# A change to a kernel

A Trainium2 kernel in raw Bass. Each change is traced through the code before it is run; then its result is given, and at the end why.

## The inputs

The reference program's inputs, by name, type and shape:

~~~text
dense_ctx: float32 [1024, 16]
ids: int32 [1024, 32]
tbl_0: float32 [1000, 16]
tbl_1: float32 [1250, 16]
tbl_2: float32 [1000, 16]
tbl_3: float32 [125000, 16]
tbl_4: float32 [1250, 16]
tbl_5: float32 [125000, 16]
tbl_6: float32 [1000, 16]
tbl_7: float32 [1250, 16]
tbl_8: float32 [1250, 16]
tbl_9: float32 [125000, 16]
tbl_10: float32 [12500, 16]
tbl_11: float32 [12500, 16]
tbl_12: float32 [125000, 16]
tbl_13: float32 [1250, 16]
tbl_14: float32 [125000, 16]
tbl_15: float32 [125000, 16]
tbl_16: float32 [12500, 16]
tbl_17: float32 [1250, 16]
tbl_18: float32 [1000, 16]
tbl_19: float32 [12500, 16]
tbl_20: float32 [12500, 16]
tbl_21: float32 [1250, 16]
tbl_22: float32 [1000, 16]
tbl_23: float32 [1250, 16]
tbl_24: float32 [1000, 16]
tbl_25: float32 [1250, 16]
tbl_26: float32 [1000, 16]
tbl_27: float32 [1250, 16]
tbl_28: float32 [12500, 16]
tbl_29: float32 [1250, 16]
tbl_30: float32 [1000, 16]
tbl_31: float32 [1250, 16]
W_top1: float32 [208, 512]
b_top1: float32 [512]
W_top2: float32 [512, 256]
b_top2: float32 [256]
W_top3: float32 [256, 1]
L0_rec_W0: float32 [32, 32, 64]
L0_rec_W1: float32 [32, 64, 64]
L0_rec_W2: float32 [32, 64, 64]
~~~

## The kernel

This version passes the check below.

~~~python
from contextlib import ExitStack
import numpy as np
import concourse.bass as bass
from concourse import mybir
F32 = mybir.dt.float32
BF16 = mybir.dt.bfloat16
I32 = mybir.dt.int32
ALU = mybir.AluOpType
ACT = mybir.ActivationFunctionType
AX_X = mybir.AxisListType.X
B, M, D = 1024, 32, 16
H = 64
P = 128
NT = B // P
SIDES, BLOCKS, ROWS = 2, 2, 32
COLS = D * ROWS
WIDE = BLOCKS * COLS
TILES = M * H // P
TILES0 = 16 * M // P
F1, F2 = 512, 256
NCTX = 16
PARTS = 3
ZIN = 3 * H
K3 = H + NCTX
A, Bs = 0, 1
POOL_TILES = (4, 9, 14)
DMA_TILES = (1, 3, 5, 7, 9, 11, 13, 15)
PE_TILES = [t for t in range(TILES) if t not in DMA_TILES]
COPIES = 4
PITCH = WIDE + 1024 + 64
SLOTS, POOL_SLOTS = 3, 2
EARLY = 20
PHASES = [(0, A), (0, Bs), (1, A), (1, Bs), (2, A), (2, Bs)]
STEPS = {0: TILES0, 1: TILES, 2: TILES}
def phase_start(layer, side):
    return sum(STEPS[l] for l, s in PHASES[: PHASES.index((layer, side))])
STEPS_PER_TILE = sum(STEPS[l] for l, _ in PHASES)
POOL_Z_PER_TILE = 4 * len(POOL_TILES)
DVE_Z_PER_TILE = STEPS_PER_TILE - POOL_Z_PER_TILE
ROTS_PER_TILE = SIDES * TILES0
def pairs(kind, side):
    return [(kind, side, t, c) for t in PE_TILES for c in range(BLOCKS)]
def make_units(first, last):
    at = {}
    def put(units, layer, side, step, per_step, quiet=3):
        steps = [(l, s, t) for l, s in PHASES for t in range(STEPS[l]) if t >= quiet]
        start = steps.index((layer, side, step))
        for n, u in enumerate(units):
            at.setdefault(steps[start + int(n / per_step)], []).append(u)
    if first:
        put(pairs("x0", A)[:4], 0, Bs, TILES0 - 1, 4, quiet=0)
        put(pairs("x0", A)[4:] + pairs("x0", Bs), 1, A, 0, 1.2, quiet=0)
    else:
        put(pairs("x0", Bs), 1, A, 3, 1)
        put([("h1", 0), ("h1", 1)], 1, A, 3, 1)
        put([("h2",)], 1, A, 7, 1)
        put([("y",)], 1, A, 11, 1)
    if not last:
        prepare = [("T", 0), ("T", 1)] + [("rep", s, c) for s in range(SIDES) for c in range(BLOCKS)]
        if first:
            put(prepare, 2, A, 3, 1.5)
            put(pairs("x0_next", A), 2, A, 7, 1)
        else:
            put(prepare, 1, Bs, 10, 1)
            put(pairs("x0_next", A), 2, A, 3, 0.8)
    return at
def events(first, last):
    at = make_units(first, last)
    out = []
    rots = {(A, 0): (A, 2), (A, 1): (A, 3), (A, 2): (Bs, 0), (A, 3): (Bs, 1), (Bs, 0): (Bs, 2), (Bs, 1): (Bs, 3)}
    for layer, side in PHASES:
        for step in range(STEPS[layer]):
            if layer == 0 and (side, step) in rots:
                out.append(("rot", *rots[side, step], False))
            out.append(("step", layer, side, step))
            out += [("unit", u) for u in at.get((layer, side, step), [])]
            if (layer, side, step) == (2, Bs, TILES - 2) and not last:
                out += [("rot", A, 0, True), ("rot", A, 1, True)]
        out.append(("end", layer, side))
    return out
def units_of(first, last):
    return [e[1] for e in events(first, last) if e[0] == "unit"]
PROLOGUE = [("T", 0), ("T", 1)] + [("rep", s, c) for s in range(SIDES) for c in range(BLOCKS)]
EPILOGUE = [("h1", 0), ("h1", 1), ("h2",), ("y",)]
UNITS_FIRST, UNITS_TILE, UNITS_LAST = (len(units_of(*x)) for x in ((True, False), (False, False), (False, True)))
assert not (len(PROLOGUE) % 2 or UNITS_FIRST % 2 or UNITS_TILE % 2 or UNITS_LAST % 2)
assert units_of(True, False)[-BLOCKS * len(PE_TILES):] == units_of(False, False)[-BLOCKS * len(PE_TILES):] == pairs("x0_next", A)
def units_before(i, first):
    return len(PROLOGUE) if first else i * UNITS_TILE + (len(PROLOGUE) + UNITS_FIRST - UNITS_TILE)
def x0_units(i, first, side, t):
    if first or side == Bs:
        return units_before(i, first) + (units_of(first, False).index(("x0", side, t, BLOCKS - 1)) + 1)
    return units_before(i, first) + (BLOCKS * (PE_TILES.index(t) + 1) - BLOCKS * len(PE_TILES))
def dve_steps():
    return [(l, s, t) for l, s in PHASES for t in range(STEPS[l]) if l == 0 or t not in POOL_TILES]
def pool_steps():
    return [(l, s, t) for l, s in PHASES if l for t in POOL_TILES]
def z_after(i, layer, side, t):
    return i * DVE_Z_PER_TILE + (dve_steps().index((layer, side, t)) + 1)
def reuse_wait(steps, n, slots, i):
    l, s, t = steps[n - slots]
    done = phase_start(l, s) + t + 1
    if n >= slots:
        return i * STEPS_PER_TILE + done
    if isinstance(i, int) and i == 0:
        return None
    return i * STEPS_PER_TILE + (done - STEPS_PER_TILE)
RED_PER_TILE = 8
RED_X1 = {A: 1, Bs: 2}
RED_X2 = {A: 3, Bs: 6}
RED_X3A = 5
def build(nc, ids, ctx_t, tables, sel, ident, w0a, w0b, w0d, w1, w2, wt1, bt1, wt2, bt2, wt3, out):
    with ExitStack() as stack:
        def sb(name, shape, dt=F32):
            return stack.enter_context(nc.sbuf_tensor(name, shape, dt))
        def sem(name):
            return stack.enter_context(nc.semaphore(name))
        sel_sb = sb("sel_sb", [PARTS * M, TILES + 1 + TILES0, P], BF16)
        ident_sb = sb("ident_sb", [P, P], BF16)
        w0_sb = sb("w0_sb", [P, TILES0, H])
        w0d_sb = sb("w0d_sb", [2 * M, H])
        w1_sb = sb("w1_sb", [P, TILES, H])
        w2_sb = sb("w2_sb", [P, TILES, H])
        wt1_sb = sb("wt1_sb", [P, 2, F1])
        wt2_sb = sb("wt2_sb", [P, F1 // P, F2])
        wt3_sb = sb("wt3_sb", [P, F2 // P])
        bt1_sb = sb("bt1_sb", [P, F1 // P])
        bt2_sb = sb("bt2_sb", [P, F2 // P])
        ones = sb("ones", [P, 1])
        idx = sb("idx", [P, M], I32)
        emb = sb("emb", [P, M, D])
        parts = sb("parts", [P, D, PARTS, M], BF16)
        x0t = sb("x0t", [PARTS * M, SIDES * WIDE], BF16)
        x0rep = sb("x0rep", [P, SIDES, TILES, WIDE])
        x0four = sb("x0four", [P, SIDES, WIDE])
        squares = sb("squares", [SIDES * M, WIDE])
        xk_copy = sb("xk_copy", [P, SIDES, WIDE])
        z = sb("z", [P, SLOTS, WIDE])
        z_pool = sb("z_pool", [P, POOL_SLOTS, WIDE])
        x3 = sb("x3", [P, COLS])
        in12 = sb("in12", [P, P])
        in3 = sb("in3", [K3, P])
        h1 = sb("h1", [P, F1 // P, P])
        h2 = sb("h2", [P, F2 // P, P])
        y_sb = sb("y_sb", [1, P])
        w0b_sb = z[:, 0, 0:TILES0 * H].rearrange("p (t k) -> p t k", t=TILES0)
        xk = stack.enter_context(nc.psum_tensor("xk", [P, SIDES, WIDE], F32))
        acc = stack.enter_context(nc.psum_tensor("acc", [P, SIDES, COLS], F32))
        stage = stack.enter_context(nc.psum_tensor("stage", [P, 2, COLS], F32))
        const_in = sem("const_in")
        w0_in = sem("w0_in")
        w_in = sem("w_in")
        idx_in = sem("idx_in")
        ctx_in = sem("ctx_in")
        gathered = sem("gathered")
        ones_set = sem("ones_set")
        x0_saved = [sem(f"x0_saved{side}") for side in range(SIDES)]
        x0_loaded = [{t: sem(f"x0_loaded{side}_{t}") for t in DMA_TILES} for side in range(SIDES)]
        split = sem("split")
        w0_ready = sem("w0_ready")
        unit_ready = sem("unit_ready")
        unit_taken = sem("unit_taken")
        rot_ready = sem("rot_ready")
        z_ready = sem("z_ready")
        z_pool_ready = sem("z_pool_ready")
        step_done = sem("step_done")
        xk_ready = sem("xk_ready")
        xk_copied = sem("xk_copied")
        x3_ready = sem("x3_ready")
        reduced = sem("reduced")
        y_out = sem("y_out")
        x0_dram = nc.dram_tensor("x0_dram", (SIDES, COPIES, M, PITCH), F32).ap()
        block = stack.enter_context(nc.Block())
        def wait_x0(eng, i, first, side, t):
            if t in DMA_TILES:
                eng.wait_ge(x0_loaded[side][t], i * 32 + 32)
            else:
                eng.wait_ge(unit_taken, x0_units(i, first, side, t))
        def over_tiles(eng, body, tail=1):
            body(0, True, False, False)
            with eng.Fori(1, NT - tail) as i:
                body(i, False, False, False)
            for i in range(NT - tail, NT):
                body(i, False, i == NT - 1, i == NT - 2)
        @block.sync
        def _(sp):
            sp.sem_inc(y_out, 16)
            sp.dma_start(idx[:], ids[0:P, :]).then_inc(idx_in, 16)
            sp.dma_start(sel_sb[:], sel).then_inc(const_in, 16)
            sp.dma_start(ident_sb[:], ident).then_inc(const_in, 16)
            sp.dma_start(w0_sb[:], w0a).then_inc(w0_in, 16)
            sp.dma_start(w0b_sb, w0b).then_inc(w0_in, 16)
            for s in range(SIDES):
                sp.dma_start(w0d_sb[s * M:(s + 1) * M, :], w0d).then_inc(w_in, 16)
            sp.dma_start(w1_sb[:], w1).then_inc(w_in, 16)
            sp.dma_start(w2_sb[:], w2).then_inc(w_in, 16)
            sp.dma_start(wt1_sb[:, 0, :], wt1[0:P, :]).then_inc(w_in, 16)
            sp.dma_start(wt1_sb[0:K3, 1, :], wt1[P:P + K3, :]).then_inc(w_in, 16)
            sp.dma_start(wt2_sb[:], wt2.rearrange("(t p) n -> p t n", p=P)).then_inc(w_in, 16)
            sp.dma_start(wt3_sb[:], wt3).then_inc(w_in, 16)
            sp.dma_start(bt1_sb[:], bt1).then_inc(w_in, 16)
            sp.dma_start(bt2_sb[:], bt2).then_inc(w_in, 16)
            sp.wait_ge(gathered, 16 * M)
            sp.dma_start(idx[:], ids[P:2 * P, :]).then_inc(idx_in, 16)
            def save_x0(side):
                sp.dma_start(x0_dram[side, :, :, 0:WIDE].rearrange("r m n -> (r m) n"),
                             x0four[:, side, :]).then_inc(x0_saved[side], 16)
            def load_x0(side, t):
                for j in range(P // H):
                    sp.dma_start(x0rep[j * H:(j + 1) * H, side, t, :],
                                 x0_dram[side, :, 2 * t + j, 0:WIDE].unsqueeze(1).to_broadcast(
                                     [COPIES, H // COPIES, WIDE])).then_inc(x0_loaded[side][t], 16)
            sp.wait_ge(unit_taken, len(PROLOGUE))
            for side in range(SIDES):
                save_x0(side)
            for side in range(SIDES):
                sp.wait_ge(x0_saved[side], 16)
                for t in DMA_TILES:
                    load_x0(side, t)
            def body(i, first, last, before_last):
                units = units_of(first, last)
                if not first:
                    sp.wait_ge(unit_ready, units_before(i, first) + (units.index(("h1", 1)) + 1))
                sp.dma_start(in3[H:K3, :], ctx_t[:, bass.ds(i * P, P)]).then_inc(ctx_in, 16)
                if not first:
                    sp.wait_ge(unit_taken, units_before(i, first) + (units.index(("y",)) + 1))
                    sp.dma_start(out[bass.ds(i - 1, 1), :], y_sb[:]).then_inc(y_out, 16)
                if not last and not before_last:
                    sp.wait_ge(gathered, i * (16 * M) + 32 * M)
                    sp.dma_start(idx[:], ids[bass.ds(i * P + 2 * P, P), :]).then_inc(idx_in, 16)
                if not last:
                    def value(v):
                        return v if isinstance(i, int) else sp.to_reg(v)
                    for side in range(SIDES):
                        used = value(i * STEPS_PER_TILE + (phase_start(1, side) + TILES))
                        filled = value(units_before(i, first) + (units.index(("rep", side, 1)) + 1))
                        sp.wait_ge(step_done, used)
                        sp.wait_ge(unit_taken, filled)
                        save_x0(side)
                    for side in range(SIDES):
                        for n, t in enumerate(DMA_TILES):
                            saved = value(i * 16 + 32)
                            used = value(i * STEPS_PER_TILE + (phase_start(2, side) + t + 1))
                            if n == 0:
                                sp.wait_ge(x0_saved[side], saved)
                            sp.wait_ge(step_done, used)
                            load_x0(side, t)
            over_tiles(sp, body, tail=2)
            sp.wait_ge(unit_taken, units_before(NT - 1, False) + UNITS_LAST + len(EPILOGUE))
            sp.dma_start(out[NT - 1:NT, :], y_sb[:]).then_inc(y_out, 16)
            sp.wait_ge(y_out, 16 * NT + 16)
        @block.gpsimd
        def _(pool):
            def gathers(tables_now):
                for m in tables_now:
                    pool.indirect_dma_start(
                        out=emb[:, m, :], out_offset=None, in_=tables[m],
                        in_offset=bass.IndirectOffsetOnAxis(ap=idx[:, m:m + 1], axis=0),
                    ).then_inc(gathered, 16)
            def split_parts(j):
                one = ones[:, 0:1].unsqueeze(2).to_broadcast([P, M, D])
                part = [parts[:, :, n, :].rearrange("p d m -> p m d") for n in range(PARTS)]
                pool.wait_ge(gathered, j * (16 * M) + 16 * M)
                pool.tensor_mul(part[0], emb[:], one).then_inc(split, 1)
                pool.wait_ge(split, j * 4 + 1)
                pool.tensor_sub(emb[:], emb[:], part[0]).then_inc(split, 1)
                pool.wait_ge(split, j * 4 + 2)
                pool.tensor_mul(part[1], emb[:], one).then_inc(split, 1)
                pool.wait_ge(split, j * 4 + 3)
                pool.tensor_sub(part[2], emb[:], part[1]).then_inc(split, 1)
            pool.memset(ones[:], 1.0).then_inc(ones_set, 1)
            pool.wait_ge(ones_set, 1)
            pool.wait_ge(idx_in, 16)
            gathers(range(M))
            split_parts(0)
            pool.wait_ge(split, 4)
            pool.wait_ge(idx_in, 32)
            gathers(range(EARLY))
            def body(i, first, last, before_last):
                units = units_of(first, last)
                steps = pool_steps()
                def product(n):
                    layer, side, t = steps[n]
                    if layer == 1:
                        wait_x0(pool, i, first, side, t)
                    pool.wait_ge(xk_copied, i * 4 + PHASES.index((layer, side)) - 1)
                    used = reuse_wait(steps, n, POOL_SLOTS, i)
                    if used is not None:
                        pool.wait_ge(step_done, used)
                    pool.tensor_mul(z_pool[:, n % POOL_SLOTS, :], x0rep[:, side, t, :],
                                    xk_copy[:, side, :]).then_inc(z_pool_ready, 1)
                if not last:
                    gathers(range(EARLY, EARLY + 8))
                product(0)
                if not last:
                    gathers(range(EARLY + 8, EARLY + 10))
                product(1)
                if not last:
                    gathers(range(EARLY + 10, M))
                product(2)
                if not last:
                    pool.wait_ge(unit_ready, units_before(i, first))
                    split_parts(i + 1)
                    if not before_last:
                        pool.wait_ge(split, i * 4 + 8)
                        pool.wait_ge(idx_in, i * 16 + 48)
                done = 0
                for n in range(3, POOL_Z_PER_TILE):
                    product(n)
                    if not last and not before_last:
                        more = EARLY * (n - 2) // (POOL_Z_PER_TILE - 3)
                        gathers(range(done, more))
                        done = more
            over_tiles(pool, body, tail=2)
        @block.tensor
        def _(pe):
            def spread(dst, w, at):
                for h in range(2):
                    mm = pe.matmul(dst[h * H:(h + 1) * H, :], sel_sb[:, w, h * H:(h + 1) * H],
                                   x0t[:, at:at + COLS], start=True, stop=True)
                return mm
            def make(u, n):
                bank = stage[:, n % 2, :]
                if u[0] == "T":
                    bank = bank.bitcast(BF16)
                    for k in range(D // 2):
                        d = u[1] * (D // 2) + k
                        last = pe.transpose(bank[0:PARTS * M, k * P:(k + 1) * P],
                                            parts[:, d, :, :].rearrange("p a m -> p (a m)"), ident_sb[:])
                elif u[0] in ("rep", "x0", "x0_next"):
                    w = TILES if u[0] == "rep" else u[2]
                    side, c = u[1], u[-1]
                    at = (side * BLOCKS + c) * COLS
                    last = spread(bank, w, at)
                elif u[0] == "h1":
                    for m in range(2 * u[1], 2 * u[1] + 2):
                        o = bank[:, (m % 2) * P:(m % 2 + 1) * P]
                        pe.matmul(o, wt1_sb[:, 0, m * P:(m + 1) * P], in12[:], start=True, stop=False)
                        last = pe.matmul(o, wt1_sb[0:K3, 1, m * P:(m + 1) * P], in3[:], start=False, stop=True)
                elif u[0] == "h2":
                    for m in range(F2 // P):
                        for k in range(F1 // P):
                            last = pe.matmul(bank[:, m * P:(m + 1) * P], wt2_sb[:, k, m * P:(m + 1) * P],
                                             h1[:, k, :], start=(k == 0), stop=(k == F1 // P - 1))
                else:
                    for k in range(F2 // P):
                        last = pe.matmul(bank[0:1, 0:P], wt3_sb[:, k:k + 1], h2[:, k, :],
                                         start=(k == 0), stop=(k == F2 // P - 1))
                last.then_inc(unit_ready, 1)
            def rotate(side, t):
                dst = stage if t % 2 else xk[:, side, :].rearrange("p (c n) -> p c n", c=BLOCKS)
                for c in range(BLOCKS):
                    at = (side * BLOCKS + c) * COLS
                    mm = spread(dst[:, c, :], TILES + 1 + t, at)
                mm.then_inc(rot_ready, 1)
            pe.wait_ge(const_in, 32)
            for n, u in enumerate(PROLOGUE):
                if u == ("T", 0):
                    pe.wait_ge(split, 4)
                if n >= 2:
                    pe.wait_ge(unit_taken, n - 1 if n > 2 else 2)
                make(u, n)
            rotate(A, 0)
            pe.wait_ge(unit_taken, len(PROLOGUE))
            rotate(A, 1)
            pe.wait_ge(w0_ready, 1)
            pe.wait_ge(w_in, 16 * 10)
            def body(i, first, last, before_last):
                units = units_of(first, last)
                base = units_before(i, first)
                n = 0
                pool_n = 0
                for e in events(first, last):
                    if e[0] == "rot":
                        _, side, t, following = e
                        if following and t == 0:
                            pe.wait_ge(reduced, i * RED_PER_TILE + RED_X2[A])
                        elif following:
                            pe.wait_ge(unit_taken, base + len(units))
                        elif (side, t) == (Bs, 0):
                            if not first:
                                pe.wait_ge(reduced, i * RED_PER_TILE + (RED_X2[Bs] - RED_PER_TILE))
                        else:
                            pe.wait_ge(z_ready, z_after(i, 0, *((side, t - 2) if t >= 2 else (A, 3))))
                        rotate(side, t)
                    elif e[0] == "unit":
                        u = e[1]
                        if n >= 2:
                            pe.wait_ge(unit_taken, base + (n - 1))
                        if u == ("T", 0):
                            pe.wait_ge(split, i * 4 + 8)
                        if u == ("rep", 0, 0):
                            pe.wait_ge(unit_taken, base + (units.index(("T", 1)) + 1))
                        if u == ("h1", 0):
                            pe.wait_ge(reduced, i * RED_PER_TILE)
                            pe.wait_ge(ctx_in, i * 16)
                        if u[0] == "h2":
                            pe.wait_ge(unit_taken, base + (units.index(("h1", 1)) + 1))
                        if u[0] == "y":
                            pe.wait_ge(unit_taken, base + (units.index(("h2",)) + 1))
                        make(u, n)
                        n += 1
                    elif e[0] == "step":
                        _, layer, side, t = e
                        w = {0: w0_sb, 1: w1_sb, 2: w2_sb}[layer]
                        if layer == 0 and t == 0:
                            if not first:
                                pe.wait_ge(x3_ready, i * 2 + (side - 1))
                            for c in range(BLOCKS):
                                pe.matmul(acc[c * H:(c + 1) * H, side, :], w0d_sb[side * M:(side + 1) * M, :],
                                          squares[side * M:(side + 1) * M, c * COLS:(c + 1) * COLS],
                                          start=True, stop=False)
                        if layer and t in POOL_TILES:
                            src = z_pool[:, pool_n % POOL_SLOTS, :]
                            pool_n += 1
                            pe.wait_ge(z_pool_ready, i * POOL_Z_PER_TILE + pool_n)
                        else:
                            src = z[:, dve_steps().index((layer, side, t)) % SLOTS, :]
                            pe.wait_ge(z_ready, z_after(i, layer, side, t))
                        for c in range(BLOCKS):
                            mm = pe.matmul(acc[c * H:(c + 1) * H, side, :], w[:, t, :],
                                           src[:, c * COLS:(c + 1) * COLS],
                                           start=(layer > 0 and t == 0), stop=(t == STEPS[layer] - 1))
                        mm.then_inc(step_done, 1)
            over_tiles(pe, body)
            taken = units_before(NT - 1, False) + UNITS_LAST
            pe.wait_ge(reduced, NT * RED_PER_TILE)
            pe.wait_ge(ctx_in, NT * 16)
            for n, u in enumerate(EPILOGUE):
                pe.wait_ge(unit_taken, taken + (n if n >= 2 else 0))
                make(u, n)
        @block.scalar
        def _(act):
            def take(u, bank_n, ready, i):
                bank = stage[:, bank_n % 2, :]
                act.wait_ge(unit_ready, ready)
                if u[0] == "T":
                    src = bank.bitcast(BF16)[0:PARTS * M, :].rearrange("p (d q b) -> p d q b", q=SIDES * BLOCKS, b=ROWS)
                    dst = x0t[:, :].rearrange("p (q d b) -> p d q b", q=SIDES * BLOCKS, b=ROWS)
                    half = D // 2
                    op = act.activation(dst[:, u[1] * half:(u[1] + 1) * half], src, ACT.Copy)
                elif u[0] == "rep":
                    _, side, c = u
                    act.activation(x0four[:, side, c * COLS:(c + 1) * COLS], bank, ACT.Copy)
                    op = act.activation(squares[side * M:(side + 1) * M, c * COLS:(c + 1) * COLS],
                                        bank[side * M:(side + 1) * M, :], ACT.Square)
                elif u[0] in ("x0", "x0_next"):
                    _, side, t, c = u
                    op = act.activation(x0rep[:, side, t, c * COLS:(c + 1) * COLS], bank, ACT.Copy)
                elif u[0] == "h1":
                    for m in range(2 * u[1], 2 * u[1] + 2):
                        op = act.activation(h1[:, m, :], bank[:, (m % 2) * P:(m % 2 + 1) * P], ACT.Relu,
                                            bias=bt1_sb[:, m:m + 1])
                elif u[0] == "h2":
                    for m in range(F2 // P):
                        op = act.activation(h2[:, m, :], bank[:, m * P:(m + 1) * P], ACT.Relu,
                                            bias=bt2_sb[:, m:m + 1])
                else:
                    act.wait_ge(y_out, i * 16)
                    op = act.activation(y_sb[:], bank[0:1, 0:P], ACT.Copy)
                op.then_inc(unit_taken, 1)
            for n, u in enumerate(PROLOGUE):
                take(u, n, n + 1, None)
            def body(i, first, last, before_last):
                units = units_of(first, last)
                n = 0
                for e in events(first, last):
                    if e[0] == "unit":
                        if e[1] == ("h1", 0):
                            act.wait_ge(w_in, 16 * 10)
                        take(e[1], n, units_before(i, first) + (n + 1), i)
                        n += 1
                    elif e[0] == "end":
                        _, layer, side = e
                        act.wait_ge(step_done, i * STEPS_PER_TILE + (phase_start(layer, side) + STEPS[layer]))
                        if layer == 2:
                            if side == Bs:
                                act.wait_ge(reduced, i * RED_PER_TILE + RED_X3A)
                            elif not first:
                                act.wait_ge(reduced, i * RED_PER_TILE)
                            act.activation(x3[:], acc[:, side, :], ACT.Relu).then_inc(x3_ready, 1)
                            continue
                        if layer == 1:
                            act.wait_ge(reduced, i * RED_PER_TILE + RED_X1[side])
                        elif not first:
                            act.wait_ge(reduced, i * RED_PER_TILE + (RED_X2[side] - RED_PER_TILE))
                        for c in range(BLOCKS):
                            for half in range(2):
                                op = act.activation(xk[half * H:(half + 1) * H, side, c * COLS:(c + 1) * COLS],
                                                    acc[c * H:(c + 1) * H, side, :], ACT.Relu)
                        op.then_inc(xk_ready, 1)
                        ph = PHASES.index((layer, side)) + 1
                        act.wait_ge(xk_ready, i * 4 + ph)
                        act.activation(xk_copy[:, side, :], xk[:, side, :], ACT.Copy).then_inc(xk_copied, 1)
            over_tiles(act, body)
            for n, u in enumerate(EPILOGUE):
                take(u, n, units_before(NT - 1, False) + UNITS_LAST + n + 1, NT)
        @block.vector
        def _(dve):
            dve.wait_ge(w0_in, 32)
            dve.tensor_add(w0_sb[:, 0:TILES0 - 1, :], w0_sb[:, 0:TILES0 - 1, :], w0b_sb[:, 0:TILES0 - 1, :])
            dve.tensor_add(w0_sb[0:P - M, TILES0 - 1, :], w0_sb[0:P - M, TILES0 - 1, :],
                           w0b_sb[0:P - M, TILES0 - 1, :]).then_inc(w0_ready, 1)
            dve.wait_ge(w0_ready, 1)
            def sum_12(layer, side):
                lo = (layer - 1) * H
                src = xk[lo:lo + H, side, :].rearrange("p (c d b) -> p c b d", c=BLOCKS, d=D)
                dst = in12[lo:lo + H, side * BLOCKS * ROWS:(side + 1) * BLOCKS * ROWS].rearrange(
                    "p (c b) -> p c b", c=BLOCKS)
                dve.tensor_reduce(dst, src, AX_X, ALU.add).then_inc(reduced, 1)
            def sum_3(side, count):
                dve.wait_ge(x3_ready, count)
                for c in range(BLOCKS):
                    at = (side * BLOCKS + c) * ROWS
                    dve.tensor_reduce(in3[0:H, at:at + ROWS],
                                      x3[c * H:(c + 1) * H, :].rearrange("p (d b) -> p b d", d=D),
                                      AX_X, ALU.add).then_inc(reduced, 1)
            def body(i, first, last, before_last):
                units = units_of(first, last)
                for n, (layer, side, t) in enumerate(dve_steps()):
                    used = reuse_wait(dve_steps(), n, SLOTS, i)
                    if used is not None:
                        dve.wait_ge(step_done, used)
                    if layer == 0:
                        dve.wait_ge(rot_ready, i * ROTS_PER_TILE + (side * TILES0 + t + 1))
                        if (side, t) == (A, 0):
                            if first:
                                dve.wait_ge(unit_taken, len(PROLOGUE))
                            else:
                                dve.wait_ge(unit_taken, x0_units(i, first, A, 0))
                        src = stage if t % 2 else xk[:, side, :].rearrange("p (c n) -> p c n", c=BLOCKS)
                        dve.tensor_mul(z[:, n % SLOTS, :].rearrange("p (c n) -> p c n", c=BLOCKS), src[:, :, :],
                                       x0four[:, side, :].rearrange("p (c n) -> p c n", c=BLOCKS)
                                       ).then_inc(z_ready, 1)
                    else:
                        if layer == 1:
                            wait_x0(dve, i, first, side, t)
                        if t == 0:
                            dve.wait_ge(xk_copied, i * 4 + PHASES.index((layer, side)) - 1)
                        dve.tensor_mul(z[:, n % SLOTS, :], xk[:, side, :], x0rep[:, side, t, :]).then_inc(z_ready, 1)
                    if (layer, side, t) == (0, Bs, 1) and not first:
                        sum_3(Bs, i * 2)
                    if (layer, t) == (1, 10):
                        if side == A and not first:
                            dve.wait_ge(unit_ready, units_before(i, first) + (units.index(("h1", 1)) + 1))
                        sum_12(1, side)
                    if (layer, side, t) == (2, A, 6) or (layer, side, t) == (2, Bs, 8):
                        sum_12(2, side)
                    if (layer, side, t) == (2, Bs, 5):
                        sum_3(A, i * 2 + 1)
            over_tiles(dve, body)
            sum_3(Bs, 2 * NT)
def kernel(**inputs):
    import ml_dtypes
    import concourse.bacc as bacc
    from concourse.bass_utils import run_bass_kernel_spmd
    f = {k: np.asarray(v) for k, v in inputs.items()}
    row = np.arange(M)
    pick = np.zeros((M, TILES + 1 + TILES0, P), np.float32)
    for p in range(P):
        for t in range(TILES):
            pick[2 * t + p // H, t, p] = 1
        pick[p % M, TILES, p] = 1
        for t in range(TILES0):
            pick[(p + 4 * t + p // M + 1) % M, TILES + 1 + t, p] = 1
    sel = np.concatenate([pick] * PARTS).astype(ml_dtypes.bfloat16)
    s = 4 * np.arange(TILES0)[:, None, None] + np.arange(4)[None, :, None] + 1
    there = (row + s) % M
    here = np.broadcast_to(row, there.shape)
    w0 = f["L0_rec_W0"]
    as_w0 = lambda w: np.ascontiguousarray(w.reshape(TILES0, P, H).transpose(1, 0, 2))
    as_w = lambda w: np.ascontiguousarray(w.reshape(TILES, P, H).transpose(1, 0, 2))
    arrays = {
        "ids": f["ids"],
        "ctx_t": np.ascontiguousarray(f["dense_ctx"].T),
        **{f"tbl_{m}": f[f"tbl_{m}"] for m in range(M)},
        "sel": sel,
        "ident": np.eye(P, dtype=ml_dtypes.bfloat16),
        "w0a": as_w0(w0[here, there]),
        "w0b": as_w0(w0[there, here]),
        "w0d": np.ascontiguousarray(w0[row, row]),
        "w1": as_w(f["L0_rec_W1"]),
        "w2": as_w(f["L0_rec_W2"]),
        "wt1": f["W_top1"],
        "bt1": np.ascontiguousarray(f["b_top1"].reshape(F1 // P, P).T),
        "wt2": f["W_top2"],
        "bt2": np.ascontiguousarray(f["b_top2"].reshape(F2 // P, P).T),
        "wt3": np.ascontiguousarray(f["W_top3"].reshape(F2 // P, P).T),
    }
    nc = bacc.Bacc("TRN2", target_bir_lowering=False, num_devices=1)
    ap = {n: nc.dram_tensor(n, a.shape, mybir.dt.from_np(a.dtype), kind="ExternalInput").ap()
          for n, a in arrays.items()}
    out = nc.dram_tensor("y", (NT, P), F32, kind="ExternalOutput").ap()
    build(nc, ap["ids"], ap["ctx_t"], [ap[f"tbl_{m}"] for m in range(M)], ap["sel"], ap["ident"], ap["w0a"],
          ap["w0b"], ap["w0d"], ap["w1"], ap["w2"], ap["wt1"], ap["bt1"], ap["wt2"], ap["bt2"], ap["wt3"], out)
    r = run_bass_kernel_spmd(nc, [arrays], core_ids=[0])
    return r.results[0]["y"].reshape(B, 1)
~~~

## The check

Each version is built for the chip and then run in the instruction-level simulator with its race detector on. The run must end, and the outputs must be finite and agree with the reference within bounds. A version can fail by a data race, a semaphore race, a deadlock, NaN or inf, wrong values, a read of memory that it has not written, or a refusal by the build. The simulator fills memory that was never written with NaN and refuses most reads of bytes that still belong to an earlier tile. The race detector takes semaphore waits and drains, with what follows from them, as order. Queue order serves between TensorE's matmuls and transposes, except in the row-tile case below; on another engine it does not order a compute instruction's write after an earlier compute instruction's read, whatever the distance. It also counts as data races, when nothing orders them, two engines on one PSUM bank and 32-partition quadrant, reads included; two matmuls from different row tiles of one tiling mode into one bank and quadrant; and two Pool instructions in which different Q7 cores both read or both write the same 16 partitions, the cores being counted from each operand's start partition. A wait on an engine's compute instruction covers its earlier compute instructions. Most reads of SBUF or PSUM bytes last written under another tensor's name are refused, padding included.

## Change 1, to the kernel above

~~~diff
--- before.py
+++ after.py
@@ -23,8 +23,8 @@
 ZIN = 3 * H
 K3 = H + NCTX
 A, Bs = 0, 1
-POOL_TILES = (4, 9, 14)
-DMA_TILES = (1, 3, 5, 7, 9, 11, 13, 15)
+POOL_TILES = {(1, 0): (4, 9, 14), (1, 1): (3, 7, 11, 14), (2, 0): (3, 7, 11, 14), (2, 1): (4, 9, 14)}
+DMA_TILES = (1, 3, 5, 6, 7, 9, 10, 11, 13, 15)
 PE_TILES = [t for t in range(TILES) if t not in DMA_TILES]
 COPIES = 4
 PITCH = WIDE + 1024 + 64
@@ -35,7 +35,7 @@
 def phase_start(layer, side):
     return sum(STEPS[l] for l, s in PHASES[: PHASES.index((layer, side))])
 STEPS_PER_TILE = sum(STEPS[l] for l, _ in PHASES)
-POOL_Z_PER_TILE = 4 * len(POOL_TILES)
+POOL_Z_PER_TILE = sum(len(tiles) for tiles in POOL_TILES.values())
 DVE_Z_PER_TILE = STEPS_PER_TILE - POOL_Z_PER_TILE
 ROTS_PER_TILE = SIDES * TILES0
 def pairs(kind, side):
@@ -92,23 +92,32 @@
         return units_before(i, first) + (units_of(first, False).index(("x0", side, t, BLOCKS - 1)) + 1)
     return units_before(i, first) + (BLOCKS * (PE_TILES.index(t) + 1) - BLOCKS * len(PE_TILES))
 def dve_steps():
-    return [(l, s, t) for l, s in PHASES for t in range(STEPS[l]) if l == 0 or t not in POOL_TILES]
+    return [(l, s, t) for l, s in PHASES for t in range(STEPS[l]) if t not in POOL_TILES.get((l, s), ())]
 def pool_steps():
-    return [(l, s, t) for l, s in PHASES if l for t in POOL_TILES]
+    return [(l, s, t) for l, s in PHASES for t in POOL_TILES.get((l, s), ())]
 def z_after(i, layer, side, t):
     return i * DVE_Z_PER_TILE + (dve_steps().index((layer, side, t)) + 1)
-def reuse_wait(steps, n, slots, i):
-    l, s, t = steps[n - slots]
+def slots_of(count, slots):
+    turn = [n % slots for n in range(count)]
+    if turn[-1] == 0:
+        turn[-1] = 1
+    return turn
+def reuse_wait(steps, n, turn, i):
+    back = next(b for b in range(1, len(steps)) if turn[n - b] == turn[n])
+    l, s, t = steps[n - back]
     done = phase_start(l, s) + t + 1
-    if n >= slots:
+    if n >= back:
         return i * STEPS_PER_TILE + done
     if isinstance(i, int) and i == 0:
         return None
     return i * STEPS_PER_TILE + (done - STEPS_PER_TILE)
-RED_PER_TILE = 8
-RED_X1 = {A: 1, Bs: 2}
-RED_X2 = {A: 3, Bs: 6}
-RED_X3A = 5
+DVE_TURN = slots_of(DVE_Z_PER_TILE, SLOTS)
+POOL_TURN = slots_of(POOL_Z_PER_TILE, POOL_SLOTS)
+SUM_AT = {(0, A): (0, A, 2), (0, Bs): (1, A, 1), (1, A): (1, A, 7), (1, Bs): (1, Bs, 6), (2, A): (2, A, 6), (2, Bs): (2, Bs, 6)}
+INPUTS_AT = {(0, A): [(2, Bs)], (1, A): [(0, A), (0, Bs)], (1, Bs): [(1, A)], (2, A): [(1, Bs)], (2, Bs): [(2, A)]}
+SUM_AT = {at: PHASES[n - 1] for n, at in enumerate(SUM_AT.values())}
+def outputs_before(i, layer, side):
+    return i * len(PHASES) + PHASES.index((layer, side))
 def build(nc, ids, ctx_t, tables, sel, ident, w0a, w0b, w0d, w1, w2, wt1, bt1, wt2, bt2, wt3, out):
     with ExitStack() as stack:
         def sb(name, shape, dt=F32):
@@ -137,7 +146,8 @@
         xk_copy = sb("xk_copy", [P, SIDES, WIDE])
         z = sb("z", [P, SLOTS, WIDE])
         z_pool = sb("z_pool", [P, POOL_SLOTS, WIDE])
-        x3 = sb("x3", [P, COLS])
+        layer_out = sb("layer_out", [P, COLS])
+        row_sums = sb("row_sums", [P, len(PHASES), ROWS])
         in12 = sb("in12", [P, P])
         in3 = sb("in3", [K3, P])
         h1 = sb("h1", [P, F1 // P, P])
@@ -166,8 +176,9 @@
         step_done = sem("step_done")
         xk_ready = sem("xk_ready")
         xk_copied = sem("xk_copied")
-        x3_ready = sem("x3_ready")
+        layer_out_ready = sem("layer_out_ready")
         reduced = sem("reduced")
+        inputs_in = sem("inputs_in")
         y_out = sem("y_out")
         x0_dram = nc.dram_tensor("x0_dram", (SIDES, COPIES, M, PITCH), F32).ap()
         block = stack.enter_context(nc.Block())
@@ -284,10 +295,10 @@
                     if layer == 1:
                         wait_x0(pool, i, first, side, t)
                     pool.wait_ge(xk_copied, i * 4 + PHASES.index((layer, side)) - 1)
-                    used = reuse_wait(steps, n, POOL_SLOTS, i)
+                    used = reuse_wait(steps, n, POOL_TURN, i)
                     if used is not None:
                         pool.wait_ge(step_done, used)
-                    pool.tensor_mul(z_pool[:, n % POOL_SLOTS, :], x0rep[:, side, t, :],
+                    pool.tensor_mul(z_pool[:, POOL_TURN[n], :], x0rep[:, side, t, :],
                                     xk_copy[:, side, :]).then_inc(z_pool_ready, 1)
                 if not last:
                     gathers(range(EARLY, EARLY + 8))
@@ -374,13 +385,10 @@
                     if e[0] == "rot":
                         _, side, t, following = e
                         if following and t == 0:
-                            pe.wait_ge(reduced, i * RED_PER_TILE + RED_X2[A])
+                            pass
                         elif following:
                             pe.wait_ge(unit_taken, base + len(units))
-                        elif (side, t) == (Bs, 0):
-                            if not first:
-                                pe.wait_ge(reduced, i * RED_PER_TILE + (RED_X2[Bs] - RED_PER_TILE))
-                        else:
+                        elif (side, t) != (Bs, 0):
                             pe.wait_ge(z_ready, z_after(i, 0, *((side, t - 2) if t >= 2 else (A, 3))))
                         rotate(side, t)
                     elif e[0] == "unit":
@@ -392,7 +400,7 @@
                         if u == ("rep", 0, 0):
                             pe.wait_ge(unit_taken, base + (units.index(("T", 1)) + 1))
                         if u == ("h1", 0):
-                            pe.wait_ge(reduced, i * RED_PER_TILE)
+                            pe.wait_ge(inputs_in, i * len(INPUTS_AT))
                             pe.wait_ge(ctx_in, i * 16)
                         if u[0] == "h2":
                             pe.wait_ge(unit_taken, base + (units.index(("h1", 1)) + 1))
@@ -403,19 +411,20 @@
                     elif e[0] == "step":
                         _, layer, side, t = e
                         w = {0: w0_sb, 1: w1_sb, 2: w2_sb}[layer]
+                        if t == 0 and not (first and layer == 0):
+                            pe.wait_ge(layer_out_ready, outputs_before(i, (layer + 2) % 3, side) +
+                                       (1 if layer else 1 - len(PHASES)))
                         if layer == 0 and t == 0:
-                            if not first:
-                                pe.wait_ge(x3_ready, i * 2 + (side - 1))
                             for c in range(BLOCKS):
                                 pe.matmul(acc[c * H:(c + 1) * H, side, :], w0d_sb[side * M:(side + 1) * M, :],
                                           squares[side * M:(side + 1) * M, c * COLS:(c + 1) * COLS],
                                           start=True, stop=False)
-                        if layer and t in POOL_TILES:
-                            src = z_pool[:, pool_n % POOL_SLOTS, :]
+                        if t in POOL_TILES.get((layer, side), ()):
+                            src = z_pool[:, POOL_TURN[pool_n], :]
                             pool_n += 1
                             pe.wait_ge(z_pool_ready, i * POOL_Z_PER_TILE + pool_n)
                         else:
-                            src = z[:, dve_steps().index((layer, side, t)) % SLOTS, :]
+                            src = z[:, DVE_TURN[dve_steps().index((layer, side, t))], :]
                             pe.wait_ge(z_ready, z_after(i, layer, side, t))
                         for c in range(BLOCKS):
                             mm = pe.matmul(acc[c * H:(c + 1) * H, side, :], w[:, t, :],
@@ -424,7 +433,7 @@
                         mm.then_inc(step_done, 1)
             over_tiles(pe, body)
             taken = units_before(NT - 1, False) + UNITS_LAST
-            pe.wait_ge(reduced, NT * RED_PER_TILE)
+            pe.wait_ge(inputs_in, NT * len(INPUTS_AT))
             pe.wait_ge(ctx_in, NT * 16)
             for n, u in enumerate(EPILOGUE):
                 pe.wait_ge(unit_taken, taken + (n if n >= 2 else 0))
@@ -459,6 +468,14 @@
                     act.wait_ge(y_out, i * 16)
                     op = act.activation(y_sb[:], bank[0:1, 0:P], ACT.Copy)
                 op.then_inc(unit_taken, 1)
+            def inputs(phases):
+                for layer, side in phases:
+                    dst = in12[layer * H:(layer + 1) * H, :] if layer < 2 else in3[0:H, :]
+                    for c in range(BLOCKS):
+                        at = (side * BLOCKS + c) * ROWS
+                        op = act.activation(dst[:, at:at + ROWS],
+                                            row_sums[c * H:(c + 1) * H, PHASES.index((layer, side)), :], ACT.Copy)
+                op.then_inc(inputs_in, 1)
             for n, u in enumerate(PROLOGUE):
                 take(u, n, n + 1, None)
             def body(i, first, last, before_last):
@@ -473,26 +490,23 @@
                     elif e[0] == "end":
                         _, layer, side = e
                         act.wait_ge(step_done, i * STEPS_PER_TILE + (phase_start(layer, side) + STEPS[layer]))
-                        if layer == 2:
-                            if side == Bs:
-                                act.wait_ge(reduced, i * RED_PER_TILE + RED_X3A)
-                            elif not first:
-                                act.wait_ge(reduced, i * RED_PER_TILE)
-                            act.activation(x3[:], acc[:, side, :], ACT.Relu).then_inc(x3_ready, 1)
-                            continue
-                        if layer == 1:
-                            act.wait_ge(reduced, i * RED_PER_TILE + RED_X1[side])
-                        elif not first:
-                            act.wait_ge(reduced, i * RED_PER_TILE + (RED_X2[side] - RED_PER_TILE))
-                        for c in range(BLOCKS):
-                            for half in range(2):
-                                op = act.activation(xk[half * H:(half + 1) * H, side, c * COLS:(c + 1) * COLS],
-                                                    acc[c * H:(c + 1) * H, side, :], ACT.Relu)
-                        op.then_inc(xk_ready, 1)
-                        ph = PHASES.index((layer, side)) + 1
-                        act.wait_ge(xk_ready, i * 4 + ph)
-                        act.activation(xk_copy[:, side, :], xk[:, side, :], ACT.Copy).then_inc(xk_copied, 1)
+                        if layer < 2:
+                            for c in range(BLOCKS):
+                                for half in range(2):
+                                    op = act.activation(xk[half * H:(half + 1) * H, side, c * COLS:(c + 1) * COLS],
+                                                        acc[c * H:(c + 1) * H, side, :], ACT.Relu)
+                            op.then_inc(xk_ready, 1)
+                            act.wait_ge(xk_ready, i * 4 + (PHASES.index((layer, side)) + 1))
+                            act.activation(xk_copy[:, side, :], xk[:, side, :], ACT.Copy).then_inc(xk_copied, 1)
+                        before = outputs_before(i, layer, side)
+                        if not (first and (layer, side) == (0, A)):
+                            act.wait_ge(reduced, before)
+                        act.activation(layer_out[:], acc[:, side, :], ACT.Relu).then_inc(layer_out_ready, 1)
+                        if (layer, side) in INPUTS_AT and not (first and (layer, side) == (0, A)):
+                            inputs(INPUTS_AT[layer, side])
             over_tiles(act, body)
+            act.wait_ge(reduced, NT * len(PHASES))
+            inputs(INPUTS_AT[0, A])
             for n, u in enumerate(EPILOGUE):
                 take(u, n, units_before(NT - 1, False) + UNITS_LAST + n + 1, NT)
         @block.vector
@@ -502,23 +516,14 @@
             dve.tensor_add(w0_sb[0:P - M, TILES0 - 1, :], w0_sb[0:P - M, TILES0 - 1, :],
                            w0b_sb[0:P - M, TILES0 - 1, :]).then_inc(w0_ready, 1)
             dve.wait_ge(w0_ready, 1)
-            def sum_12(layer, side):
-                lo = (layer - 1) * H
-                src = xk[lo:lo + H, side, :].rearrange("p (c d b) -> p c b d", c=BLOCKS, d=D)
-                dst = in12[lo:lo + H, side * BLOCKS * ROWS:(side + 1) * BLOCKS * ROWS].rearrange(
-                    "p (c b) -> p c b", c=BLOCKS)
-                dve.tensor_reduce(dst, src, AX_X, ALU.add).then_inc(reduced, 1)
-            def sum_3(side, count):
-                dve.wait_ge(x3_ready, count)
-                for c in range(BLOCKS):
-                    at = (side * BLOCKS + c) * ROWS
-                    dve.tensor_reduce(in3[0:H, at:at + ROWS],
-                                      x3[c * H:(c + 1) * H, :].rearrange("p (d b) -> p b d", d=D),
-                                      AX_X, ALU.add).then_inc(reduced, 1)
+            def sum_over_d(phase, ready):
+                dve.wait_ge(layer_out_ready, ready)
+                dve.tensor_reduce(row_sums[:, PHASES.index(phase), :],
+                                  layer_out[:].rearrange("p (d b) -> p b d", d=D), AX_X, ALU.add
+                                  ).then_inc(reduced, 1)
             def body(i, first, last, before_last):
-                units = units_of(first, last)
                 for n, (layer, side, t) in enumerate(dve_steps()):
-                    used = reuse_wait(dve_steps(), n, SLOTS, i)
+                    used = reuse_wait(dve_steps(), n, DVE_TURN, i)
                     if used is not None:
                         dve.wait_ge(step_done, used)
                     if layer == 0:
@@ -529,7 +534,7 @@
                             else:
                                 dve.wait_ge(unit_taken, x0_units(i, first, A, 0))
                         src = stage if t % 2 else xk[:, side, :].rearrange("p (c n) -> p c n", c=BLOCKS)
-                        dve.tensor_mul(z[:, n % SLOTS, :].rearrange("p (c n) -> p c n", c=BLOCKS), src[:, :, :],
+                        dve.tensor_mul(z[:, DVE_TURN[n], :].rearrange("p (c n) -> p c n", c=BLOCKS), src[:, :, :],
                                        x0four[:, side, :].rearrange("p (c n) -> p c n", c=BLOCKS)
                                        ).then_inc(z_ready, 1)
                     else:
@@ -537,19 +542,15 @@
                             wait_x0(dve, i, first, side, t)
                         if t == 0:
                             dve.wait_ge(xk_copied, i * 4 + PHASES.index((layer, side)) - 1)
-                        dve.tensor_mul(z[:, n % SLOTS, :], xk[:, side, :], x0rep[:, side, t, :]).then_inc(z_ready, 1)
-                    if (layer, side, t) == (0, Bs, 1) and not first:
-                        sum_3(Bs, i * 2)
-                    if (layer, t) == (1, 10):
-                        if side == A and not first:
-                            dve.wait_ge(unit_ready, units_before(i, first) + (units.index(("h1", 1)) + 1))
-                        sum_12(1, side)
-                    if (layer, side, t) == (2, A, 6) or (layer, side, t) == (2, Bs, 8):
-                        sum_12(2, side)
-                    if (layer, side, t) == (2, Bs, 5):
-                        sum_3(A, i * 2 + 1)
+                        dve.tensor_mul(z[:, DVE_TURN[n], :], xk[:, side, :], x0rep[:, side, t, :]).then_inc(z_ready, 1)
+                    if (layer, side, t) in SUM_AT:
+                        phase = SUM_AT[layer, side, t]
+                        if phase != (2, Bs):
+                            sum_over_d(phase, outputs_before(i, *phase) + 1)
+                        elif not first:
+                            sum_over_d(phase, i * len(PHASES))
             over_tiles(dve, body)
-            sum_3(Bs, 2 * NT)
+            sum_over_d((2, Bs), NT * len(PHASES))
 def kernel(**inputs):
     import ml_dtypes
     import concourse.bacc as bacc
~~~

### Trace

1. The hunks, in the diff's order.
- `POOL_TILES` becomes a dict per (layer, side). `DMA_TILES` grows to ten, leaving `PE_TILES` = 0,2,4,8,12,14.
- `POOL_Z_PER_TILE` becomes a sum over the dict.
- `dve_steps`, `pool_steps`, `slots_of`, `reuse_wait` and the `*_TURN` lists decide the slots of `z` and `z_pool`.
- `SUM_AT`, `INPUTS_AT` and `outputs_before` are new; the RED constants go.
- `x3` becomes `layer_out`; `row_sums` and semaphore `inputs_in` are new; `x3_ready` becomes `layer_out_ready`.
- Pool and PE use the turn lists. PE loses its waits on `reduced`, and gains `layer_out_ready` at each t == 0 and `inputs_in` before h1.
- ACT gains `inputs(...)` and one `layer_out` per phase, and drops its `reduced` waits before `xk`.
- DVE replaces `sum_12` and `sum_3` by `sum_over_d`.

2. Counts. Steps per tile 8+64 = 72. Pool 3+4+4+3 = 14, DVE 58. `pairs` gives 12 units a side. First tile 24+6+12 = 42, middle 12+4+6+12 = 34, last 16, prologue 6: all even. `units_before(1)` = 34+14 = 48 = 6+42. The trailing 12 units are `x0_next` in both: in the first tile at (2,A,7..15) and (2,Bs,3..5), with prepare ending at (2,A,6); in the middle at offsets 0,1,2,3,5,6,7,8,10,11,12,13 from (2,A,3), the last at (2,Bs,3). The asserts hold.

3. Slots. `DVE_TURN` is n%3, with n=57 changed from 0 to 1. The tail (2,Bs) 11,12,13,15 has turns 0,1,2,1. n=57 finds back 2 and waits for step 12. Next tile: n=0 finds back 4 (step 11), n=1 back 2 (step 15), n=2 back 4 (step 13), n=3 back 3. In tile 0 the first three return None, being n < back. `POOL_TURN` ends in 1 by itself; back is always 2. PE reads by the same lists. Does n=1 waiting for (2,Bs,15) close a loop? PE reaches that step after rotations at (2,Bs,14), which wait only on `unit_taken`. No loop closes.

4. Overwriting `x0rep`. Is an `x0_next` unit written before the layer 2 reader of that tile finishes? Middle tile: 0 at steps 3,4; 2 at 5,6; 4 at 8,9; 8 at 10,11; 12 at 13,14; 14 at 15 and Bs 3. Each follows its own PE step, which waited for `z_ready` or `z_pool_ready`. First tile: tile 8 at 13,14, tile 12 at 15, tile 14 in Bs. DMA tiles 6 and 10 are loaded after `step_done` for phase_start(2,side)+t+1, so their readers are finished too.

5. Engines changing between layers. Pool handles tile 3 of A only in layer 2, where `if layer == 1: wait_x0` is skipped. Who orders it after the load? Pool waits `xk_copied` 4i+3; ACT raised that after `step_done` for all of (1,A), where DVE's (1,A,3) waited `x0_loaded[0][3]` for 32i+32. The chain also covers DVE reading tile 4 of A in layer 2, through its own `xk_copied` wait at t == 0. The next load is issued only after layer 2 has used the tile, so no early increment meets the wait. In tile 0, A tiles 4, 8, 12, 14 come from units after steps 0; 1,2; 3,4; 5, all before use.

6. Pool order. Products 0..2 are (1,A) 4,9,14; then `split_parts(i+1)`; product 3 is (1,Bs,3). The split waits for gathers already issued and for earlier units. PE needs the split at (1,Bs,10) at the earliest. `EARLY * (n-2) // 11` reaches 20 at n=13, so all early gathers are issued.

7. `SUM_AT` after the second line: (0,A,2)→(2,Bs), (1,A,1)→(0,A), (1,A,7)→(0,Bs), (1,Bs,6)→(1,A), (2,A,6)→(1,Bs), (2,Bs,6)→(2,A). Is any key a Pool tile, so that its sum never runs? (1,Bs) has 3,7,11,14, and 6 is not among them; (2,A,6) and (2,Bs,6) are DVE steps. All six fire. `reduced`: 5 in tile 0, 6 each in seven more, 1 at the end: 48 = NT*6. `layer_out_ready` is 48. `inputs_in` is 4+35+1 = 40.

8. Deadlock around the single `layer_out`. ACT at end (0,Bs) waits `reduced` 6i+1, raised after DVE's (1,A,1). That step needs `xk_copied` 4i+1 (earlier on ACT), `step_done` of (0,Bs,2), tile 0 units taken at (0,Bs,3), before this end, and a finished load. Nothing later on ACT is needed. End (1,A) waits 6i+2 from (1,A,7), which waits for end (0,Bs). Ends (1,Bs), (2,A), (2,Bs) wait for sums at their own step 6. End (0,A) waits 6i from (0,A,2), which waits for end (2,Bs) of the previous tile. No circle.

9. `layer_out` is overwritten only once `reduced` covers its previous sum. `row_sums` entries: ACT reads (0,A),(0,Bs) at end (1,A) behind `reduced` 6i+2; the others likewise behind 3, 4, 5 and 6i. DVE rewrites an entry a tile later behind a later `layer_out_ready`, which covers ACT's earlier copies. For (2,Bs), the read follows output 6i+1, and the next write waits for 6i+6. It holds.

10. `in12` and `in3`. h1 in tile i waits `inputs_in` 5i, met at end (0,A). ACT overwrites `in12` at end (1,A), after taking both h1 units of steps 3 and 4, so those matmuls are complete. Rows 0:64 are layer 0 and 64:128 layer 1, as the old sums of `xk` had them; columns (side*2+c)*32 match. The context DMA writes rows 64:80 of `in3`, disjoint from ACT's rows.

11. Removed `reduced` waits guarded `xk` against DVE sums, which no longer read it. Can rotate(A,0) at (2,Bs,14), now under `pass`, strike a remaining reader? DVE's last read of `xk[A]` is (2,A,15), whose `z_ready` PE already waited for; ACT's copy precedes DVE's (2,A,0). (Bs,0) follows (2,Bs,15) in the same way. ACT's write of `xk` follows `step_done`, which covers DVE readers.

12. `acc`: does PE start a phase while ACT reads that bank? t == 0 of layer 1 or 2 waits for the previous layer's output on that side; layer 0 waits for outputs_before(i,2,side)-5, which is 6i-1 for A and 6i for B. Tile 0 skips layer 0 only. The two sides are separate 2 KiB banks, so the Trainium skill's PSUM page finds no bank × quadrant shared in time.

13. Legality. ACT copies move 64 partitions between starts 0 and 64, SBUF to SBUF. DVE's reduce has one SBUF input over 128 partitions, along the free axis. Both are ordinary.

14. Space in bytes per partition. Constants and weights (`sel_sb` through `ones`): 5376+256+1024+256+4096+4096+4096+4096+8+16+8+4 = 23332. idx 128, emb 2048, parts 3072, x0t 4096, x0rep 131072, x0four 8192, squares 4096, xk_copy 8192, z 12288, z_pool 8192: 204708. layer_out 2048, row_sums 768, in12 512, in3 512, h1 2048, h2 1024, y_sb 512: 212132. The Trainium skill's SBUF page gives 224-16 KiB, about 208 KiB. About 700 bytes remain; rounding four tiny tensors to 32 bytes costs 92. It fits, narrowly, unless the builder reserves much more, which is not printed.

15. No fault follows from the printed lines. The riskiest new access is the `row_sums` copy into `in12` and `in3`, closed by `act.wait_ge(reduced, before)` ahead of it and by the h1 takes before end (1,A). The remaining doubt is the SBUF margin, then a missed ordering. The forecast is that the version passes.

Verdict before the run: it passes the check (chance of passing: 84 in 100).

### Result

The version passed the check.

## Why change 1 passed

A near version failed with a data race:

~~~text
RaceCondition: Single-core race (core 0)
WRITE(z) without proper synchronization with prior op READ(z) which is PE instruction #307, but this WRITE is only synchronized with PE instructions through #302.
Prior Instruction I-1570 :  PE Matmult wait:S[z_ready]>=58 out=[dt.float32@acc_set+512:[[1024, 64], [1, 512]]] in=[dt.float32@z_set:[[3072, 128], [1, 512]], dt.float32@w2_sb_set+960:[[1024, 128], [1, 64]]] start_tensor_calc=False stop_tensor_calc=True tile_size=(128, 64) tile_position=(0, 0) 
[cut]
~~~

From that version to this one (the hunks that bear on the fault; one other is left out):

~~~diff
--- before.py
+++ after.py
@@ -98,12 +98,20 @@
 def z_after(i, layer, side, t):
     return i * DVE_Z_PER_TILE + (dve_steps().index((layer, side, t)) + 1)
-def reuse_wait(steps, n, slots, i):
-    l, s, t = steps[n - slots]
+def slots_of(count, slots):
+    turn = [n % slots for n in range(count)]
+    if turn[-1] == 0:
+        turn[-1] = 1
+    return turn
+def reuse_wait(steps, n, turn, i):
+    back = next(b for b in range(1, len(steps)) if turn[n - b] == turn[n])
+    l, s, t = steps[n - back]
     done = phase_start(l, s) + t + 1
-    if n >= slots:
+    if n >= back:
         return i * STEPS_PER_TILE + done
     if isinstance(i, int) and i == 0:
         return None
     return i * STEPS_PER_TILE + (done - STEPS_PER_TILE)
+DVE_TURN = slots_of(DVE_Z_PER_TILE, SLOTS)
+POOL_TURN = slots_of(POOL_Z_PER_TILE, POOL_SLOTS)
 SUM_AT = {(0, A): (0, A, 2), (0, Bs): (1, A, 1), (1, A): (1, A, 7), (1, Bs): (1, Bs, 6), (2, A): (2, A, 6), (2, Bs): (2, Bs, 6)}
 INPUTS_AT = {(0, A): [(2, Bs)], (1, A): [(0, A), (0, Bs)], (1, Bs): [(1, A)], (2, A): [(1, Bs)], (2, Bs): [(2, A)]}
@@ -413,9 +421,9 @@
                                           start=True, stop=False)
                         if t in POOL_TILES.get((layer, side), ()):
-                            src = z_pool[:, pool_n % POOL_SLOTS, :]
+                            src = z_pool[:, POOL_TURN[pool_n], :]
                             pool_n += 1
                             pe.wait_ge(z_pool_ready, i * POOL_Z_PER_TILE + pool_n)
                         else:
-                            src = z[:, dve_steps().index((layer, side, t)) % SLOTS, :]
+                            src = z[:, DVE_TURN[dve_steps().index((layer, side, t))], :]
                             pe.wait_ge(z_ready, z_after(i, layer, side, t))
                         for c in range(BLOCKS):
@@ -516,5 +524,5 @@
             def body(i, first, last, before_last):
                 for n, (layer, side, t) in enumerate(dve_steps()):
-                    used = reuse_wait(dve_steps(), n, SLOTS, i)
+                    used = reuse_wait(dve_steps(), n, DVE_TURN, i)
                     if used is not None:
                         dve.wait_ge(step_done, used)
@@ -527,5 +535,5 @@
                                 dve.wait_ge(unit_taken, x0_units(i, first, A, 0))
                         src = stage if t % 2 else xk[:, side, :].rearrange("p (c n) -> p c n", c=BLOCKS)
-                        dve.tensor_mul(z[:, n % SLOTS, :].rearrange("p (c n) -> p c n", c=BLOCKS), src[:, :, :],
+                        dve.tensor_mul(z[:, DVE_TURN[n], :].rearrange("p (c n) -> p c n", c=BLOCKS), src[:, :, :],
                                        x0four[:, side, :].rearrange("p (c n) -> p c n", c=BLOCKS)
                                        ).then_inc(z_ready, 1)
@@ -535,5 +543,5 @@
                         if t == 0:
                             dve.wait_ge(xk_copied, i * 4 + PHASES.index((layer, side)) - 1)
-                        dve.tensor_mul(z[:, n % SLOTS, :], xk[:, side, :], x0rep[:, side, t, :]).then_inc(z_ready, 1)
+                        dve.tensor_mul(z[:, DVE_TURN[n], :], xk[:, side, :], x0rep[:, side, t, :]).then_inc(z_ready, 1)
                     if (layer, side, t) in SUM_AT:
                         phase = SUM_AT[layer, side, t]
~~~

The weak place is the seam between row tiles in `z`. There are now 58 DVE products per row tile, and 58 is not a multiple of `SLOTS` = 3. With `n % SLOTS`, n=57, which is (2,Bs,15), and n=0 of the next tile both use slot 0. The near version's `steps[n - slots]` made n=0 wait for n=55, (2,Bs,12), in slot 1.

The message fits: the PE read waits `z_ready` >= 58, starts at offset 0 of `z_set`, and uses `w2_sb_set+960`, which is tile 15. The write is likely n=0 of the next tile. Its `rot_ready` wait covers `rotate(A, 0)`, likely ending at #302. Four matmuls of `rotate(A, 1)` follow, so #307 opens step 15.

Here `turn[-1] = 1` moves n=57 to slot 1, and `turn[n - b] == turn[n]` finds the true previous user:
- n=0 waits for step 11.
- n=1 waits for step 15.
- n=2 waits for step 13.

PE reads through the same `DVE_TURN`. The deciding rule comes from the check: a compute instruction's write into a reused slot that another engine reads must be ordered after its last reader by waits or drains, with what follows from them; here it is DVE's wait on `step_done`. The kernel before the change had 60 products, a multiple of 3, which protected `n % SLOTS`. The 14 Pool products divide by 2, so `POOL_TURN` changes nothing.

The trace in hindsight. Step 3 decided it. It recounts the changed slot of n=57 and the seam waits correctly (back 4, 2, 4, 3) and rules out the cycle at n=1. It does not say what the plain modulus would have broken, and step 15 names the `row_sums` copy as the riskiest access instead.

Step 4 is false in one detail: "tile 12 at 15". In the first tile only its first unit follows (2,A,15); the second follows (2,Bs,3). Both still come after the reader, (2,A,12).

The other counts hold: 48 increments of `reduced`, 40 of `inputs_in`, and 212132 bytes. The pass settles the SBUF margin for this build, and the doubt about a missed ordering for the simulator's checks. No chip run is shown.

To carry over. When work moves between engines and changes the products per loop trip, check that the count still divides by the slots, or that each reuse wait names the slot's true last user across the trip boundary.
